# A change to a kernel

A Trainium2 kernel in raw Bass. Each change is traced through the code before it is run; then its result is given, and at the end why.

## The inputs

From the reference program:

~~~python
kernel_name = 'mk_audio_tower_d1_tok_audfeat512_r4_853c15'
~~~

The reference program's inputs, by name, type and shape:

~~~text
x: float32 [8, 64, 1000]
L0_tok_W1: float32 [202, 808]
L0_tok_b1: float32 [808]
L0_tok_W2: float32 [808, 128]
L0_tok_b2: float32 [128]
L0_attn_A: float32 [32, 32]
L0_attn_B: float32 [32, 128]
L0_attn_C: float32 [128, 32]
L0_attn_D: float32 [128]
L0_attn_log_dt: float32 [128]
L0_attn_W_out: float32 [128, 128]
L0_attn_b_out: float32 [128]
L0_ffn_Wuz: float32 [256, 128]
L0_ffn_buz: float32 [256]
L0_ffn_Wwz: float32 [256, 256]
L0_ffn_bwz: float32 [256]
L0_ffn_Wur: float32 [256, 128]
L0_ffn_bur: float32 [256]
L0_ffn_Wwr: float32 [256, 256]
L0_ffn_bwr: float32 [256]
L0_ffn_Wu: float32 [256, 128]
L0_ffn_bu: float32 [256]
L0_ffn_Ww: float32 [256, 256]
L0_ffn_bw: float32 [256]
L0_ffn_Wo: float32 [128, 256]
L0_ffn_bo: float32 [128]
~~~

## The kernel

This version passes the check below. Parts that the changes do not touch are left out, as marked.

~~~python
from contextlib import ExitStack
import concourse.bass as bass
from concourse import mybir
ALU = mybir.AluOpType
ACT = mybir.ActivationFunctionType
F32 = mybir.dt.float32
BF16 = mybir.dt.bfloat16
F16 = mybir.dt.float16
U32 = mybir.dt.uint32
AX = mybir.AxisListType.X
HALF_PI = 1.5707963267948966
TINY = 1e-30
TINY_POWER = 1e-34
# ... lines 14 to 21 left out
W_SCALE = 2.0 ** 8
H_SCALE = 2.0 ** 14
G_SCALE = W_SCALE * H_SCALE
W_CLAMP = 60000.0
OUT_AT, NORM_AT, TRANSPOSE_AT, LOGIT_AT, GATES_AT = 2, 4, 5, 6, 7
def audio_tower(nc, x, W1, b1, W2, b2, A, Bm, C, D, log_dt, W_out, b_out,
                Wuz, buz, Wwz, bwz, Wur, bur, Wwr, bwr, Wu, bu, Ww, bw, Wo, bo, dft, out):
    NB, NC, LEN = x.shape
    KP = dft.shape[0]
    PATCH = 2 * KP
    NS = LEN // PATCH
    NF = PATCH // 2 + 1
    T = NC * NS
    NT = T * NB
    HID = W1.shape[1]
    DM = W2.shape[1]
    N = A.shape[0]
    H = Wwz.shape[0]
    KH = H // 128
    CH = 16
    CT = CH * NB
    NCH = T // CH
    MC = -(-HID // 128)
    ML = HID - 128 * (MC - 1)
    NP = 4
    CP = NC // NP
    PT = CP * NS * NB
    HT = PT // 2
    QS = (-(-PT // CT) + 1) // 2, (PT // CT) // 2
    NG = 2 * NP
    GM = QS[0] * CT
    S0 = -(-NS // 2)
    assert CT == 128 and DM == 128 and KH == 2 and CP * NB == 128 and PT % CT == 0 and HT <= 512 and H == 256
    with ExitStack() as ctx:
        def sb(name, shape, dt=F32):
            return ctx.enter_context(nc.sbuf_tensor(name, shape, dt))
        def sem(name):
            return ctx.enter_context(nc.semaphore(name))
        x_sb = sb("x_sb", [128, NP, LEN])
        dft_sb = sb("dft_sb", [KP, 2, 2, NF])
        ident = sb("ident", [128, 128])
        ident_bf = sb("ident_bf", [128, 128], BF16)
        patT = sb("patT", [KP, 2, PT])
        magT = sb("magT", [NF, NT])
        angT = sb("angT", [NF, NT])
        absre = sb("absre", [NF, PT])
        imag = sb("imag", [NF, NP, PT])
        absim = sb("absim", [NF, NP, PT])
        neghalf = sb("neghalf", [NF, NP, PT])
        re2 = sb("re2", [NF, PT])
        im2 = sb("im2", [NF, PT])
        power = sb("power", [NF, PT])
        denom = sb("denom", [NF, PT])
        rdenom = sb("rdenom", [NF, PT])
        expo_ln = sb("expo_ln", [128, QS[0]])
# ... lines 77 to 82 stand in the diff
        vec_rows = sb("vec_rows", [1, 3, DM])
        ones_row = sb("ones_row", [1, 128])
        ones_sq = sb("ones_sq", [N, N])
        b2_bc = sb("b2_bc", [128, DM])
        bout_bc = sb("bout_bc", [128, DM])
        bo_bc = sb("bo_bc", [128, DM])
# ... lines 89 to 98 left out
        Wout_sb = sb("Wout_sb", [128, DM])
        WoutT = sb("WoutT", [128, DM])
        WDT = sb("WDT", [128, DM])
        C_sb = sb("C_sb", [DM, N])
        WCT = sb("WCT", [N, DM])
        Dcol = sb("Dcol", [DM, 1])
        A_sb = sb("A_sb", [N, N])
        AT = sb("AT", [N, N])
        B_sb = sb("B_sb", [N, DM])
        dtrow = sb("dtrow", [1, DM])
        dtsum = sb("dtsum", [1, 1])
        dtcol = sb("dtcol", [128, 1])
# ... lines 111 to 113 left out
        sqsum = sb("sqsum", [N, 1])
        scale0 = sb("scale0", [N, 1])
# ... lines 116 to 139 left out
        gin = sb("gin", [128, CH, 3, KH * NB])
        gparts = sb("gparts", [128, 3, CH, 3, KH * NB], BF16)
        gres = sb("gres", [128, CH // 2, KH * NB])
        SW = KH * NB
# ... lines 144 to 154 left out
        hchunk = sb("hchunk", [128, KH, CH, NB])
        logit = sb("logit", [128, DM])
        tanh_o = sb("tanh_o", [128, DM])
        sig_o = sb("sig_o", [128, DM])
        res = sb("res", [128, DM])
# ... lines 160 to 167 stand in the diff
        ps_s = [bank(0, N, CT // 2), bank(3, N, CT // 2)]
        ps_p = bank(2, 128, CT)
        ps_x = [bank(1, 128, CT), ps_p]
        ps_o = bank(7, 128, DM)
        x_in = [sem(f"x_in{g}") for g in range(NP)]
        dft_in = sem("dft_in")
        tok_in = sem("tok_in")
        rows_in = sem("rows_in")
        ssm_in = sem("ssm_in")
        gru_in = sem("gru_in")
        consts = sem("consts")
# ... lines 179 to 185 left out
        absre_done = sem("absre_done")
        rden_done = sem("rden_done")
        fold_done = sem("fold_done")
        re_read = sem("re_read")
        im_read = sem("im_read")
        re2_im2 = sem("re2_im2")
        absim_done = sem("absim_done")
        power_done = sem("power_done")
        mag_done = sem("mag_done")
        den_done = sem("den_done")
        tang_done = sem("tang_done")
        atan_done = sem("atan_done")
        sign_done = sem("sign_done")
        ang_done = sem("ang_done")
        su_act = sem("su_act")
        su_dve = sem("su_dve")
        su_pool = sem("su_pool")
        su_pe = sem("su_pe")
        sq_psum = sem("sq_psum")
# ... lines 205 to 259 left out
        logit_done = sem("logit_done")
        tanho_done = sem("tanho_done")
        sigo_done = sem("sigo_done")
        res_done = sem("res_done")
# ... lines 264 to 269 stand in the diff
        def group(n):
            return PT * (n // 2) + (n % 2) * GM, QS[n % 2]
        def msize(m):
            return 128 if m < MC - 1 else ML
        def gate_cols(m):
            return slice(m * NB, (m + 1) * NB)
        HALVES = 2 * NEWTON
        SLOTS, taken = {}, EARLY
        for n in range(NG):
            for m in range(MC):
# ... lines 280 to 284 left out
        for n in (NG - 2, NG - 1):
            for m in range(MC):
                for slot in range(2):
                    if (n, m) >= (NG - 2, SCAN_PIECE) and scanned < CH + SCAN_AHEAD:
                        SCANS[n, m, slot] = scanned
                        scanned += 1
        assert taken == HALVES and (NG - 2, SCAN_PIECE - 1, 0) not in SLOTS
        def newton_bank(i):
            at = [key[0] for key, j in SLOTS.items() if j == i]
            b = 2 if at and (at[0] % 2 or at[0] >= NG - 2) else 7
            return bank(b, N, N), bank(b, N, 2 * N)
        OUT_T = out.rearrange("b t d -> t b d")
        def scan(v, dst):
            return v.tensor_tensor_scan(out=dst, data0=coef[:].rearrange("p s i -> p (s i)"),
                                        data1=addend[:].rearrange("p s i -> p (s i)"), initial=0.0,
                                        op0=ALU.mult, op1=ALU.add)
        block = ctx.enter_context(nc.Block())
# ... lines 302 to 310 stand in the diff
                load(g)
            sp.dma_start(W1_sb[:], W1.rearrange("(k p) h -> p k h", p=NF)).then_inc(tok_in, 16)
            sp.dma_start(W2_sb[:, 0:MC - 1, :],
                         W2[0:128 * (MC - 1), :].rearrange("(m p) d -> p m d", p=128)).then_inc(tok_in, 16)
            sp.dma_start(W2_sb[0:ML, MC - 1, :], W2[128 * (MC - 1):HID, :]).then_inc(tok_in, 16)
            for g, (w, u) in enumerate(((Wwr, Wur), (Wwz, Wuz), (Ww, Wu))):
                sp.dma_start(wnat[:, g, :, :], w.rearrange("(m p) k -> p m k", p=128)).then_inc(gru_in, 16)
                sp.dma_start(wunat[:, g, :, :], u.rearrange("(m p) k -> p m k", p=128)).then_inc(gru_in, 16)
            sp.dma_start(wonat[:], Wo).then_inc(gru_in, 16)
            def store(c):
                sp.wait_ge(res_done, c + 1)
                sp.dma_start(OUT_T[bass.ds(c * CH, CH)], res[:]).then_inc(out_dma, 16)
            with sp.Fori(0, NCH) as c:
                store(c)
            sp.wait_ge(out_dma, 16 * NCH)
        @block.gpsimd
        def _(pool):
            pool.memset(ident[:], 0.0).then_inc(su_pool, 1)
            pool.memset(bias_rows[:], 0.0).then_inc(su_pool, 1)
# ... lines 330 to 343 stand in the diff
            for z in (XY[:].rearrange("p a n -> p (a n)"), Dn[:], negMT[:], AbarT[:], states[:]):
                pool.memset(z, 0.0).then_inc(consts, 1)
            pool.memset(coef[:].rearrange("p a n -> p (a n)"), 0.0).then_inc(consts, 1)
            pool.memset(addend[:].rearrange("p a n -> p (a n)"), 0.0).then_inc(consts, 1)
            pool.memset(hseq[:].rearrange("p a b n -> p (a b n)"), 0.0).then_inc(consts, 1)
            pool.memset(h_hi[:].rearrange("p a n -> p (a n)"), 0.0).then_inc(consts, 1)
            pool.memset(h_lo[:], 0.0).then_inc(consts, 1)
            pool.wait_ge(consts, 1)
# ... lines 352 to 365 stand in the diff
                pool.wait_ge(wT_done, g + 1)
                pool.tensor_scalar(part[0], src, W_CLAMP, -W_CLAMP, ALU.min, ALU.max).then_inc(wp_done, 1)
                pool.wait_ge(wp_done, 4 * g + 1)
                pool.tensor_tensor(wres[:], src, part[0], ALU.subtract).then_inc(wp_done, 1)
                pool.wait_ge(wp_done, 4 * g + 2)
                pool.tensor_copy(part[1], wres[:]).then_inc(wp_done, 1)
                pool.wait_ge(wp_done, 4 * g + 3)
                pool.tensor_tensor(part[2], wres[:], part[1], ALU.subtract).then_inc(wp_done, 1)
                pool.wait_ge(wp_done, 4 * g + 4)
            def tok_head(n):
                nq = group(n)[1]
                if n:
                    pool.wait_ge(y0_read, n)
                pool.wait_ge(out_read, n + 1)
                for q in range(nq):
                    last = pool.tensor_tensor(h1b[:, q, :], h1[:, q, :], bout_bc[:], ALU.add)
                last.then_inc(h1b_done, 1)
                pool.wait_ge(mv_done, n + 1)
                pool.tensor_scalar(var_eps[:, 0:nq], mv[:, 0:nq, 1], EPS, None, ALU.add).then_inc(ve_done, 1)
                pool.wait_ge(ve_done, n + 1)
                pool.tensor_tensor(rstd[:, 0:nq], var_eps[:, 0:nq], expo_ln[:, 0:nq], ALU.pow).then_inc(rstd_done, 1)
            tangent(0)
            fold(0)
            pool.wait_ge(su_act, 5)
            for n in range(1, NG):
                g = (n + 1) // 2
                if n % 2 and g < NP:
                    tangent(g)
                tok_head(n - 1)
# ... lines 395 to 403 stand in the diff
                src = gin[:, s0:s0 + CH // 2, g, :]
                part = [gparts[:, i, s0:s0 + CH // 2, g, :] for i in range(3)]
                pool.wait_ge(gin_done, 6 * c + 2 * g + 2)
                pool.sem_inc(pool_passed, 1)
                pool.tensor_copy(part[0], src).then_inc(gp_chain, 1)
                pool.wait_ge(gp_chain, base + 1)
                pool.tensor_tensor(gres[:], src, part[0], ALU.subtract).then_inc(gp_chain, 1)
                pool.wait_ge(gp_chain, base + 2)
                pool.sem_inc(pool_passed, 1)
                pool.tensor_copy(part[1], gres[:]).then_inc(gp_chain, 1)
                pool.wait_ge(gp_chain, base + 3)
                pool.tensor_tensor(part[2], gres[:], part[1], ALU.subtract).then_inc(gp_chain, 1)
            def post(c):
                pool.wait_ge(mv2_done, c + 1)
                pool.sem_inc(pool_passed, 1)
                pool.tensor_scalar(vare2[:], mv2[:, 1:2], EPS, None, ALU.add).then_inc(ve2_done, 1)
# ... lines 420 to 422 left out
            def copy_states(c, half):
                s0 = half * (CH // 2)
                pool.wait_ge(h_full, CH * c + s0 + CH // 2)
                pool.sem_inc(pool_passed, 1)
                pool.tensor_copy(hchunk[:, :, s0:s0 + CH // 2].rearrange("p k t b -> p t k b"),
                                 hseq[:, s0:s0 + CH // 2, :, 1].rearrange("p t (k b) -> p t k b", k=KH)
                                 ).then_inc(hchunk_done, 1)
            def result(c, first):
                pool.wait_ge(tanho_done, c + 1)
                pool.sem_inc(pool_passed, 1)
                pool.tensor_scalar(sig_o[:], tanh_o[:], 0.5, 0.5, ALU.mult, ALU.add).then_inc(sigo_done, 1)
# ... lines 434 to 437 left out
                pool.tensor_tensor(res[:], sig_o[:], hres[:, bass.ds(c * DM, DM)],
                                   ALU.add).then_inc(res_done, 1)
            def body(c, first, last, first_store=False):
# ... lines 441 to 445 left out
                if not last:
# ... lines 447 to 451 left out
                copy_states(c, 0)
                if not last:
                    pool.wait_ge(c_psum, CH * c + CH // 2)
# ... lines 455 to 460 stand in the diff
            body(1, False, False, True)
            with pool.Fori(2, NCH - 1) as c:
                body(c, False, False)
# ... lines 464 to 467 left out
        def _(act):
# ... lines 469 to 474 left out
            act.dma_start(Wout_sb[:], W_out).then_inc(ssm_in, 16)
            for i, v in enumerate((b2, b_out, bo)):
                act.dma_start(vec_rows[:, i, :], v.rearrange("(a d) -> a d", a=1)).then_inc(ssm_in, 16)
            act.wait_ge(ssm_in, 16 * 9)
            a.activation(dtrow[:], dtrow[:], ACT.Exp).then_inc(su_act, 1)
            def copy_patches(g, h):
                cols = patches(h)[2]
# ... lines 482 to 508 stand in the diff
                    act.wait_ge(nt_psum, i // 2 + 1)
                    a.activation(Dn[0:N, :], ps_nt, ACT.Copy).then_inc(dn_done, 1)
                else:
                    act.wait_ge(nx_psum, i // 2 + 1)
# ... lines 513 to 534 stand in the diff
                copy_patches(1, h)
            def ssm_tanh(c, k):
                act.wait_ge(s_psum, CH * c + k + 1)
                k1 = k % (CH // 2)
                a.activation(states[0:N, k * NB:(k + 1) * NB], ps_s[k // (CH // 2)][:, k1 * NB:(k1 + 1) * NB],
                             ACT.Tanh).then_inc(s_done, 1)
            def copy_weights(i):
                act.wait_ge(su_pe, 4 + i)
                if i < 3:
                    a.activation(wT[:, i, :], bank(WEIGHT_BANKS[i]), ACT.Copy,
                                 scale=W_SCALE * (0.5 if i == 2 else 1.0)).then_inc(wT_done, 1)
                elif i == 3:
                    a.activation(WuT[:, 0:4, :].rearrange("p a d -> p (a d)"), bank(WEIGHT_BANKS[3]), ACT.Copy,
                                 scale=G_SCALE).then_inc(wT_done, 1)
                else:
                    b = WEIGHT_BANKS[4]
                    a.activation(WuT[:, 4:6, :].rearrange("p a d -> p (a d)"), ps[:, b, 0:256], ACT.Copy,
                                 scale=G_SCALE)
                    a.activation(WoT[:].rearrange("p a d -> p (a d)"), ps[:, b, 256:512], ACT.Copy,
                                 scale=1.0 / H_SCALE).then_inc(wT_done, 1)
            def copy_xT(n):
                t0, nq = group(n)
                act.wait_ge(xT_psum, n + 1)
                a.activation(xlnT[:, t0:t0 + nq * CT], ps_row[:, 0:nq * CT], ACT.Copy).then_inc(xT_copied, 1)
# ... lines 559 to 564 left out
            for n in range(NG):
                nt = group(n)[1] * CT
                g = n // 2 + 1
                for m in range(MC):
                    p = MC * n + m
# ... lines 570 to 572 left out
                    a.activation(hid[0:k, p % 2, 0:nt], ps_hid[p % 2][0:k, 0:nt], ACT.Gelu,
                                 bias=biasT[0:k, m:m + 1]).then_inc(gelu_done, 1)
                    serial(n, m, 1)
                    if n and m == XT_PIECE:
                        copy_xT(n - 1)
# ... lines 578 to 588 stand in the diff
                        arctangent(g)
                    if n % 2 == 1 and g + 1 < NP and m in (4, 6):
                        copy_patches(g + 1, m // 2 - 2)
                    if (n, m) in WEIGHTS_AT:
                        copy_weights(WEIGHTS_AT[n, m])
                    if n == NG - 2 and m == SCAN_PIECE - 1:
                        act.wait_ge(c_w_psum, 1)
                        a.activation(WCT[:], bank(3)[0:N, 0:DM], ACT.Copy).then_inc(wct_done, 1)
            def copy_x2T(c):
                act.wait_ge(x2T_psum, c + 1)
                a.activation(x2T[:], ps_p, ACT.Copy).then_inc(x2T_done, 1)
            def copy_gin(c, i, first):
# ... lines 601 to 604 left out
                a.activation(gin[:, :, g, gate_cols(m)],
                             ps_x[i % 2].rearrange("p (t b) -> p t b", b=NB),
                             ACT.Identity, bias=gbias[:, i:i + 1]).then_inc(gin_done, 1)
            copy_x2T(0)
            copy_xT(NG - 1)
# ... lines 610 to 616 left out
            def body(c, out_before, post_next, scan_2, scan_3):
                for j in range(CH):
# ... lines 619 to 628 left out
                    a.activation(addend[:, :, 0], ps_gate[2], ACT.Tanh, scale=1.0 / G_SCALE).then_inc(c_done, 1)
# ... lines 630 to 633 left out
                    if out_before and j == LOGIT_AT + 1:
                        act.wait_ge(logit_done, c)
                        a.activation(tanh_o[:], logit[:], ACT.Tanh, scale=0.5).then_inc(tanho_done, 1)
# ... lines 637 to 643 left out
            a.activation(tanh_o[:], logit[:], ACT.Tanh, scale=0.5).then_inc(tanho_done, 1)
        @block.vector
        def _(dve):
            v = nc.vector
            dve.wait_ge(su_act, 1)
            v.tensor_scalar(dtrow[:], dtrow[:], 1e-4, 1.0, ALU.max, ALU.min).then_inc(su_dve, 1)
            dve.wait_ge(su_dve, 1)
            v.reduce_sum(dtsum[:], dtrow[:], AX).then_inc(su_dve, 1)
            v.transpose(AT[:], A_sb[:]).then_inc(su_dve, 1)
            def copy_patches(g, h):
                cols = patches(h)[2]
# ... lines 655 to 693 stand in the diff
            dve.wait_ge(bf_ident, 3)
            dve.wait_ge(consts, 14)
            for i, src in enumerate((AT, A_sb)):
                v.scalar_tensor_tensor(out=Mt[:, i, :], in0=src[:], scalar=negdt[0:N, :], in1=eye[0:N, :],
                                       op0=ALU.mult, op1=ALU.add).then_inc(su_dve, 1)
            dve.wait_ge(su_dve, 6)
            v.tensor_tensor(sq[:], Mt[:, 0, :], Mt[:, 0, :], ALU.mult).then_inc(su_dve, 1)
# ... lines 701 to 711 stand in the diff
            v.tensor_tensor(bsum[:], biasT[:, MC:MC + 3 * KH], biasT[:, MC + 3 * KH:MC + 6 * KH],
                            ALU.add).then_inc(su_dve, 1)
            dve.wait_ge(su_dve, 12)
            v.tensor_scalar(gbias[:], bsum[:], G_SCALE, None, ALU.mult).then_inc(su_dve, 1)
            v.tensor_scalar(WDT[:], WoutT[:], Dcol[:, 0:1], None, ALU.mult).then_inc(su_dve, 1)
            dve.wait_ge(tok_in, 48)
            v.tensor_scalar(W1_sb[:, 1, :], W1_sb[:, 1, :], 2.0, None, ALU.mult).then_inc(su_dve, 1)
# ... lines 719 to 721 left out
            def residual(n):
# ... lines 723 to 725 left out
                v.tensor_tensor(hres[:, t0:t0 + nq * DM], ps_row[:, 0:nq * DM],
                                h1b[:, 0:nq, :].rearrange("p q d -> p (q d)"), ALU.add).then_inc(y0_read, 1)
            def moments(n):
                nq = group(n)[1]
                dve.wait_ge(out_psum, n + 1)
                dve.wait_ge(su_act, 5)
                if n:
                    dve.wait_ge(h1b_done, n)
                for q in range(nq):
                    last = v.tensor_tensor(h1[:, q, :], ps_out[:, q * DM:(q + 1) * DM], b2_bc[:], ALU.add)
                last.then_inc(out_read, 1)
                dve.wait_ge(out_read, n + 1)
                for q in range(nq):
                    last = v.bn_stats(stats[:, q, :], h1[:, q, :])
                last.then_inc(st_done, 1)
                dve.wait_ge(st_done, n + 1)
                for q in range(nq):
                    last = v.bn_aggr(mv[:, q, :], stats[:, q, :])
                last.then_inc(mv_done, 1)
            def norm(n):
                dve.wait_ge(rstd_done, n + 1)
                for q in range(group(n)[1]):
                    last = v.tensor_scalar(xln[:, q, :], h1[:, q, :], mv[:, q, 0:1], rstd[:, q:q + 1],
                                           ALU.subtract, ALU.mult)
                last.then_inc(xln_done, 1)
            def discretize():
                dve.wait_ge(xy_done, NEWTON)
                v.scalar_tensor_tensor(out=AbarT[0:N, :], in0=XY[0:N, 1, :], scalar=2.0, in1=eye[0:N, :],
                                       op0=ALU.mult, op1=ALU.subtract).then_inc(bar_done, 1)
                dve.wait_ge(b_psum, 1)
                v.tensor_scalar(BbarT[:], bank(2)[:, 0:N], dtcol[:, 0:1], None, ALU.mult).then_inc(bar_done, 1)
            for n in range(NG):
                g = n // 2 + 1
                if n:
                    moments(n - 1)
                if n % 2 == 0 and g < NP:
                    read_spectra(g, 0)
                if n:
                    norm(n - 1)
# ... lines 765 to 772 stand in the diff
                        copy_patches(g + 1, 0)
                    angle(g)
                if n:
                    residual(n - 1)
                if n % 2 == 0 and g < NP:
# ... lines 778 to 785 stand in the diff
                    dve.wait_ge(h2_stored, c)
                v.tensor_tensor(h2[:], ps_p, hres[:, bass.ds(c * DM, DM)], ALU.add).then_inc(h2_done, 1)
            def post_stats(c):
                dve.wait_ge(h2_done, c + 1)
# ... lines 790 to 794 left out
            def post_norm(c):
                dve.wait_ge(rstd2_done, c + 1)
                v.tensor_scalar(x2[:], h2[:], mv2[:, 0:1], rstd2[:, 0:1], ALU.subtract,
                                ALU.mult).then_inc(x2_done, 1)
# ... lines 799 to 805 stand in the diff
                    t = CH * c + j
                    h_prev = hseq[:, (j - 1) % CH, :, 1]
                    dve.wait_ge(r_done, t + 1)
                    v.scalar_tensor_tensor(out=rh_hi[:], in0=tanh_r[:], scalar=1.0, in1=h_prev,
                                           op0=ALU.add, op1=ALU.mult).then_inc(rh_hi_done, 1)
                    v.scalar_tensor_tensor(out=rh[:], in0=tanh_r[:], scalar=1.0, in1=h_prev,
                                           op0=ALU.add, op1=ALU.mult).then_inc(rh_full, 1)
                    dve.wait_ge(rh_full, t + 1)
                    v.tensor_tensor(rh_lo[:], rh[:], rh_hi[:], ALU.subtract).then_inc(rh_lo_done, 1)
                    dve.wait_ge(z_done, t + 1)
                    v.tensor_scalar(zgate[:], tanh_z[:], 0.5, 0.5, ALU.mult, ALU.add).then_inc(zg_done, 1)
                    v.tensor_scalar(coef[:, :, 1], tanh_z[:], -0.5 * H_SCALE, 0.5 * H_SCALE, ALU.mult, ALU.add).then_inc(zh_done, 1)
                    dve.wait_ge(zg_done, t + 1)
                    v.tensor_tensor(addend[:, :, 1], zgate[:], h_prev, ALU.mult).then_inc(zh_done, 1)
# ... lines 820 to 828 left out
                    v.tensor_tensor(h_lo[:], hseq[:, j, :, 1], h_hi[:, :, 1],
                                    ALU.subtract).then_inc(h_lo_done, 1)
                    if not last and j == 0:
                        post_h2(c + 1, False)
                    if not last and j == 1:
                        post_stats(c + 1)
                    if not last and j == 2:
                        post_aggr(c + 1)
                    if not last and j == NORM_AT:
                        post_norm(c + 1)
                    if not first and j == LOGIT_AT:
                        dve.wait_ge(o_psum, c)
                        v.tensor_tensor(logit[:], ps_o, bo_bc[:], ALU.add).then_inc(logit_done, 1)
# ... lines 842 to 846 left out
            v.tensor_tensor(logit[:], ps_o, bo_bc[:], ALU.add).then_inc(logit_done, 1)
        @block.tensor
        def _(pe):
            mm, tr = nc.tensor.matmul, nc.tensor.transpose
# ... lines 851 to 876 stand in the diff
                                  start=k == 0, stop=k == 1)
                last.then_inc(spec_psum, 1)
            def wait_newton(i):
                pe.wait_ge(xy_done if i % 2 else dn_done, i // 2 + 1)
            def newton(i):
# ... lines 882 to 884 left out
                if i % 2 == 0:
                    mm(ps_nt, eye2[:], eye[:], start=True, stop=False)
                    mm(ps_nt, negMT[:], XY[:, 0, :], start=False, stop=True).then_inc(nt_psum, 1)
                else:
                    mm(ps_nx[:, 0:N], XY[:, 1, :], Dn[:], start=True, stop=True)
                    mm(ps_nx[:, N:2 * N], Dn[:], XY[:, 1, :], start=True, stop=True).then_inc(nx_psum, 1)
# ... lines 891 to 914 stand in the diff
            def ssm_step(c, k, first=False):
                if not first:
                    pe.wait_ge(s_done, CH * c + k)
                k0, k1 = (k - 1) % CH, k % (CH // 2)
                mm(ps_s[k // (CH // 2)][:, k1 * NB:(k1 + 1) * NB], AbarT[:], states[:, k0 * NB:(k0 + 1) * NB],
                   start=False, stop=(k1 == CH // 2 - 1), skip_group_check=True).then_inc(s_psum, 1)
            def ssm_out(c, first):
# ... lines 922 to 924 left out
                mm(ps_p, states[0:N, :], WCT[:], start=True, stop=True).then_inc(p_psum, 1)
            def transpose_weights(i):
                b = WEIGHT_BANKS[i]
                if i == 0:
                    pe.wait_ge(gru_in, 16 * 7)
                    pe.wait_ge(re_read, 2 * NP)
                    pe.wait_ge(im_read, 2 * NP)
                if i >= 3:
                    pe.wait_ge(wT_done, i - 2)
                if i < 3:
                    for k in range(KH):
                        for m in range(KH):
                            last = tr(bank(b)[:, k * H + m * 128:k * H + (m + 1) * 128],
                                      wnat[:, i, m, k * 128:(k + 1) * 128], ident[:])
                elif i == 3:
                    for u in range(4):
                        last = tr(bank(b)[:, u * 128:(u + 1) * 128], wunat[:, u // 2, u % 2, :], ident[:])
                else:
                    for u in range(4, 6):
                        tr(bank(b)[:, (u - 4) * 128:(u - 3) * 128], wunat[:, u // 2, u % 2, :], ident[:])
                    for k in range(KH):
                        last = tr(bank(b)[:, 256 + k * 128:384 + k * 128], wonat[:, k * 128:(k + 1) * 128],
# ... lines 947 to 967 left out
            def up(n, m, half):
# ... lines 969 to 971 left out
                feats = (magT, angT)[half]
                last = mm(ps_hid[p % 2][0:k, 0:nq * CT], W1_sb[:, half, m * 128:m * 128 + k],
                          feats[:, t0:t0 + nq * CT], start=half == 0, stop=half == 1)
                if half == 1:
                    last.then_inc(hid_psum, 1)
            def down(n, m):
                nq = group(n)[1]
                p = MC * n + m
# ... lines 980 to 983 left out
                for q in range(nq):
                    last = mm(ps_out[:, q * DM:(q + 1) * DM], hid[0:k, p % 2, q * 128:(q + 1) * 128],
                              W2_sb[0:k, m, :], start=(m == 0 and q == 0), stop=(m == MC - 1),
                              skip_group_check=True)
                if m == MC - 1:
                    last.then_inc(out_psum, 1)
            def transpose_x(n):
                pe.wait_ge(xln_done, n + 1)
                for q in range(group(n)[1]):
                    last = tr(ps_row[:, q * 128:(q + 1) * 128], xln[:, q, :], ident[:])
                last.then_inc(xT_psum, 1)
            def skip(n):
                t0, nq = group(n)
                pe.wait_ge(xT_copied, n + 1)
                for q in range(nq):
# ... lines 999 to 1005 stand in the diff
                shared = n % 2 == 0 and n < NG - 2 and n > 0
                if n % 2 == 0:
                    pe.wait_ge(ang_done, n // 2 + 1)
                for m in range(MC):
# ... lines 1010 to 1017 left out
                    if n % 2 == 0 and g < NP and m in (0, 2):
                        if m == 0 and n:
                            wait_newton(SLOTS[n, 0, 0] - 1)
                        spectra(g, m // 2)
# ... lines 1022 to 1066 left out
            def recur_lo(g, state):
                for m in range(KH):
                    for k in range(KH):
                        last = mm(ps_gate[g][:, gate_cols(m)], w_first[:, g, k, m * 128:(m + 1) * 128],
# ... lines 1071 to 1073 left out
            def output_product(c, k):
                if k == 0:
                    pe.wait_ge(hchunk_done, 2 * c + 2)
                last = mm(ps_o, hchunk[:, k].rearrange("p t b -> p (t b)"), WoT[:, k, :],
# ... lines 1078 to 1180 left out
~~~

## The check

Each version is built for the chip and then run in the instruction-level simulator with its race detector on. The run must end, and the outputs must be finite and agree with the reference within bounds. A version can fail by a data race, a semaphore race, a deadlock, NaN or inf, wrong values, a read of memory that it has not written, or a refusal by the build. The simulator fills memory that was never written with NaN and refuses most reads of bytes that still belong to an earlier tile.

## Change 1, to the kernel above

~~~diff
--- before.py
+++ after.py
@@ -77,6 +77,7 @@
         W1_sb = sb("W1_sb", [NF, 2, HID])
         W2_sb = sb("W2_sb", [128, MC, DM])
         bias_rows = sb("bias_rows", [32, 128])
+        spare = sb("spare", [1, 2])
         biasT = sb("biasT", [128, 32])
         bsum = sb("bsum", [128, 3 * KH])
         gbias = sb("gbias", [128, 3 * KH])
@@ -160,8 +161,12 @@
         ps = ctx.enter_context(nc.psum_tensor("ps", [128, 8, 512], F32))
         def bank(i, p=128, w=512):
             return ps[0:p, i, 0:w]
-        ps_patT = [bank(k, KP) for k in range(2)]
-        ps_re, ps_im = bank(2, NF, HT), bank(3, NF, HT)
+        def ps_patT(k, g, h):
+            return bank(k + (4 if (g, h) == (0, 1) else 0), KP)
+        def ps_re(g, h):
+            return bank(6 if (g, h) == (0, 1) else 2, NF, HT)
+        def ps_im(g, h):
+            return bank(7 if (g, h) == (0, 1) else 3, NF, HT)
         ps_hid = [bank(4), bank(5)]
         ps_out, ps_row = bank(6), bank(7)
         ps_gate = [bank(4 + g, 128, SW) for g in range(3)]
@@ -264,6 +269,8 @@
         out_dma = sem("out_dma")
         def tile(t, g):
             return t[:, PT * g:PT * (g + 1)]
+        def half(t, h):
+            return t[:, h * HT:(h + 1) * HT]
         def patches(h):
             s0, s1 = (0, S0) if h == 0 else (S0, NS)
             return s0, s1, slice(128 * s0, 128 * s1)
@@ -302,9 +309,7 @@
         @block.sync
         def _(sp):
             def load(g):
-                for b in range(NB):
-                    sp.dma_start(x_sb[b * CP:(b + 1) * CP, g, :],
-                                 x[b, CP * g:CP * (g + 1), :]).then_inc(x_in[g], 16)
+                sp.dma_start(x_sb[:, g, :], x[:, CP * g:CP * (g + 1), :]).then_inc(x_in[g], 16)
             load(0)
             sp.dma_start(dft_sb[:], dft).then_inc(dft_in, 16)
             for g in range(1, NP):
@@ -330,14 +335,6 @@
             pool.wait_ge(su_pool, 2)
             pool.affine_select(out=ident[:], in_=ident[:], compare_op=ALU.not_equal, fill=1.0, base=0,
                                pattern=[[-1, 128]], channel_multiplier=1).then_inc(consts, 1)
-            pool.dma_start(bias_rows[0:MC - 1, :],
-                           b1[0:128 * (MC - 1)].rearrange("(m p) -> m p", p=128)).then_inc(rows_in, 16)
-            pool.dma_start(bias_rows[MC - 1:MC, 0:ML],
-                           b1[128 * (MC - 1):HID].rearrange("(m p) -> m p", m=1)).then_inc(rows_in, 16)
-            for i, v in enumerate((bur, buz, bu, bwr, bwz, bw)):
-                r = MC + KH * i
-                pool.dma_start(bias_rows[r:r + KH, :],
-                               v.rearrange("(m p) -> m p", p=128)).then_inc(rows_in, 16)
             pool.memset(ones_row[:], 1.0).then_inc(consts, 1)
             pool.memset(ones_sq[:], 1.0).then_inc(consts, 1)
             pool.memset(expo_ln[:], -0.5).then_inc(consts, 1)
@@ -352,14 +349,25 @@
             pool.tensor_copy(ident_bf[:], ident[:]).then_inc(bf_ident, 1)
             pool.tensor_copy(eye[:], ident[:, 0:N]).then_inc(bf_ident, 1)
             pool.tensor_scalar(eye2[:], ident[:, 0:N], 2.0, None, ALU.mult).then_inc(bf_ident, 1)
+            pool.dma_start(bias_rows[0:MC - 1, :],
+                           b1[0:128 * (MC - 1)].rearrange("(m p) -> m p", p=128)).then_inc(rows_in, 16)
+            pool.dma_start(bias_rows[MC - 1:MC, 0:ML],
+                           b1[128 * (MC - 1):HID].rearrange("(m p) -> m p", m=1)).then_inc(rows_in, 16)
+            for i, v in enumerate((bur, buz, bu, bwr, bwz, bw)):
+                r = MC + KH * i
+                pool.dma_start(bias_rows[r:r + KH, :],
+                               v.rearrange("(m p) -> m p", p=128)).then_inc(rows_in, 16)
             def tangent(g):
-                pool.wait_ge(rden_done, g + 1)
-                pool.wait_ge(absim_done, g + 1)
-                pool.tensor_tensor(absim[:, g, :], absim[:, g, :], rdenom[:], ALU.mult).then_inc(tang_done, 1)
+                for h in range(2):
+                    v = half(absim[:, g, :], h)
+                    pool.wait_ge(rden_done, 2 * g + h + 1)
+                    pool.wait_ge(absim_done, 2 * g + h + 1)
+                    pool.tensor_tensor(v, v, half(rdenom, h), ALU.mult).then_inc(tang_done, 1)
             def fold(g):
-                pool.wait_ge(atan_done, g + 1)
-                pool.tensor_tensor(neghalf[:, g, :], absim[:, g, :], neghalf[:, g, :],
-                                   ALU.subtract).then_inc(fold_done, 1)
+                for h in range(2):
+                    pool.wait_ge(atan_done, 2 * g + h + 1)
+                    pool.tensor_tensor(half(neghalf[:, g, :], h), half(absim[:, g, :], h),
+                                       half(neghalf[:, g, :], h), ALU.subtract).then_inc(fold_done, 1)
             def split_weights(g):
                 src = wT[:, g, :]
                 part = [w.rearrange("p k h -> p (k h)") for w in (w_first[:, g], w_rest[:, 0, g], w_rest[:, 1, g])]
@@ -395,9 +403,10 @@
                 if n % 2 and g < NP:
                     fold(g)
                 if n == NG - 2:
-                    for g in range(3):
-                        split_weights(g)
-            tok_head(NG - 1)
+                    split_weights(0)
+                    split_weights(1)
+                if n == NG - 1:
+                    split_weights(2)
             def split(c, half, g):
                 s0 = half * (CH // 2)
                 base = 24 * c + 12 * half + 4 * g
@@ -455,6 +464,7 @@
                     for g in range(3):
                         split(c + 1, 0, g)
             post(0)
+            tok_head(NG - 1)
             for g in range(3):
                 split(0, 0, g)
             body(0, True, False)
@@ -482,27 +492,32 @@
                 act.wait_ge(patT_psum, 2 * g + h + 1)
                 if g and h == 0:
                     act.wait_ge(spec_psum, 2 * g)
-                a.activation(patT[:, 0, cols], ps_patT[0][:, 0:cols.stop - cols.start],
+                a.activation(patT[:, 0, cols], ps_patT(0, g, h)[:, 0:cols.stop - cols.start],
                              ACT.Copy).then_inc(patT0_copied, 1)
             def abs_re(g, h):
                 act.wait_ge(spec_psum, 2 * g + h + 1)
                 if g and h == 0:
                     act.wait_ge(ang_done, g)
-                a.activation(absre[:, h * HT:(h + 1) * HT], ps_re, ACT.Abs).then_inc(absre_done, 1)
-            def square_re(g):
-                act.wait_ge(absre_done, 2 * g + 2)
-                a.activation(re2[:], absre[:], ACT.Square).then_inc(re2_im2, 1)
-            def square_im(g):
-                act.wait_ge(im_read, 2 * g + 2)
-                a.activation(im2[:], imag[:, g, :], ACT.Square).then_inc(re2_im2, 1)
-            def abs_im(g):
-                a.activation(absim[:, g, :], imag[:, g, :], ACT.Abs).then_inc(absim_done, 1)
+                a.activation(absre[:, h * HT:(h + 1) * HT], ps_re(g, h), ACT.Abs).then_inc(absre_done, 1)
+            def square_re(g, h):
+                act.wait_ge(absre_done, 2 * g + h + 1)
+                a.activation(half(re2, h), half(absre, h), ACT.Square).then_inc(re2_im2, 1)
+            def square_im(g, h):
+                act.wait_ge(im_read, 2 * g + h + 1)
+                a.activation(half(im2, h), half(imag[:, g, :], h), ACT.Square).then_inc(re2_im2, 1)
+            def abs_im(g, h):
+                a.activation(half(absim[:, g, :], h), half(imag[:, g, :], h), ACT.Abs).then_inc(absim_done, 1)
             def magnitude(g):
-                act.wait_ge(power_done, g + 1)
-                a.activation(tile(magT, g), power[:], ACT.Sqrt).then_inc(mag_done, 1)
+                for h in range(2):
+                    act.wait_ge(power_done, 2 * g + h + 1)
+                    a.activation(half(tile(magT, g), h), half(power, h), ACT.Sqrt).then_inc(mag_done, 1)
             def arctangent(g):
-                act.wait_ge(tang_done, g + 1)
-                a.activation(absim[:, g, :], absim[:, g, :], ACT.Arctan).then_inc(atan_done, 1)
+                for h in range(2):
+                    v = half(absim[:, g, :], h)
+                    act.wait_ge(tang_done, 2 * g + h + 1)
+                    a.activation(v, v, ACT.Arctan).then_inc(atan_done, 1)
+            def load_table(f):
+                a.activation(spare[:, 1:2], spare[:, 0:1], f)
             def newton(i):
                 ps_nt, ps_nx = newton_bank(i)
                 if i % 2 == 0:
@@ -513,22 +528,26 @@
                     a.activation(XY[0:N].rearrange("p a n -> p (a n)"), ps_nx, ACT.Copy).then_inc(xy_done, 1)
             for h in range(2):
                 copy_patches(0, h)
+            act.wait_ge(su_pe, 1)
+            a.activation(dtcol[:], bank(3)[:, 0:1], ACT.Copy, scale=1.0 / DM).then_inc(su_act, 1)
+            load_table(ACT.Sqrt)
             for h in range(2):
                 abs_re(0, h)
-            square_re(0)
-            square_im(0)
-            abs_im(0)
+                square_re(0, h)
+                square_im(0, h)
+                abs_im(0, h)
+            magnitude(0)
+            load_table(ACT.Arctan)
             act.wait_ge(su_pe, 3)
-            a.activation(dtcol[:], ps_row[:, 0:1], ACT.Copy, scale=1.0 / DM).then_inc(su_act, 1)
-            magnitude(0)
-            a.activation(WoutT[:], ps_hid[1][:, 0:128], ACT.Copy).then_inc(su_act, 1)
-            a.activation(biasT[:], ps_hid[0][:, 0:32], ACT.Copy).then_inc(su_act, 1)
-            a.activation(b2_bc[:], ps_out[:, 0:DM], ACT.Copy)
-            a.activation(bout_bc[:], ps_out[:, DM:2 * DM], ACT.Copy).then_inc(su_act, 1)
-            a.activation(bo_bc[:], ps_out[:, 2 * DM:3 * DM], ACT.Copy).then_inc(su_act, 1)
+            a.activation(WoutT[:], bank(1)[:, 0:128], ACT.Copy).then_inc(su_act, 1)
+            a.activation(biasT[:], bank(0)[:, 0:32], ACT.Copy).then_inc(su_act, 1)
+            a.activation(b2_bc[:], bank(2)[:, 0:DM], ACT.Copy)
+            a.activation(bout_bc[:], bank(2)[:, DM:2 * DM], ACT.Copy).then_inc(su_act, 1)
+            a.activation(bo_bc[:], bank(2)[:, 2 * DM:3 * DM], ACT.Copy).then_inc(su_act, 1)
             for i in range(EARLY // 2):
                 newton(i)
             arctangent(0)
+            load_table(ACT.Gelu)
             for i in range(EARLY // 2, EARLY):
                 newton(i)
             for h in range(2):
@@ -578,11 +597,15 @@
                     if n % 2 == 0 and g < NP:
                         if m == 1:
                             abs_re(g, 0)
+                        if m == 2:
+                            square_re(g, 0)
+                            square_im(g, 0)
+                            abs_im(g, 0)
                         if m == 3:
                             abs_re(g, 1)
-                            square_re(g)
-                            square_im(g)
-                            abs_im(g)
+                            square_re(g, 1)
+                            square_im(g, 1)
+                            abs_im(g, 1)
                         if m == 4:
                             magnitude(g)
                     if n % 2 == 1 and g < NP and m == 2:
@@ -655,39 +678,42 @@
                 dve.wait_ge(patT_psum, 2 * g + h + 1)
                 if g and h == 0:
                     dve.wait_ge(spec_psum, 2 * g)
-                v.tensor_scalar(patT[:, 1, cols], ps_patT[1][:, 0:cols.stop - cols.start], 0.0, None,
+                v.tensor_scalar(patT[:, 1, cols], ps_patT(1, g, h)[:, 0:cols.stop - cols.start], 0.0, None,
                                 ALU.add).then_inc(patT1_copied, 1)
             def read_spectra(g, h):
                 cols = slice(h * HT, (h + 1) * HT)
                 dve.wait_ge(spec_psum, 2 * g + h + 1)
-                v.tensor_scalar(imag[:, g, cols], ps_im, 0.0, None, ALU.add).then_inc(im_read, 1)
+                v.tensor_scalar(imag[:, g, cols], ps_im(g, h), 0.0, None, ALU.add).then_inc(im_read, 1)
                 dve.wait_ge(absre_done, 2 * g + h + 1)
-                v.tensor_scalar(neghalf[:, g, cols], ps_re, 0.0, HALF_PI, ALU.is_lt, ALU.mult).then_inc(re_read, 1)
-            def add_power(g):
-                dve.wait_ge(re2_im2, 2 * g + 2)
-                v.scalar_tensor_tensor(out=power[:], in0=re2[:], scalar=TINY_POWER, in1=im2[:],
-                                       op0=ALU.max, op1=ALU.add).then_inc(power_done, 1)
+                v.tensor_scalar(neghalf[:, g, cols], ps_re(g, h), 0.0, HALF_PI, ALU.is_lt, ALU.mult).then_inc(re_read, 1)
+            def add_power(g, h):
+                dve.wait_ge(re2_im2, 4 * g + 2 * h + 2)
+                v.scalar_tensor_tensor(out=half(power, h), in0=half(re2, h), scalar=TINY_POWER,
+                                       in1=half(im2, h), op0=ALU.max, op1=ALU.add).then_inc(power_done, 1)
             def denominator(g):
-                dve.wait_ge(mag_done, g + 1)
-                v.scalar_tensor_tensor(out=denom[:], in0=absre[:], scalar=TINY, in1=tile(magT, g),
-                                       op0=ALU.max, op1=ALU.add).then_inc(den_done, 1)
-                dve.wait_ge(den_done, g + 1)
-                v.reciprocal(rdenom[:], denom[:]).then_inc(rden_done, 1)
+                for h in range(2):
+                    dve.wait_ge(mag_done, 2 * g + h + 1)
+                    v.scalar_tensor_tensor(out=half(denom, h), in0=half(absre, h), scalar=TINY,
+                                           in1=half(tile(magT, g), h), op0=ALU.max,
+                                           op1=ALU.add).then_inc(den_done, 1)
+                for h in range(2):
+                    dve.wait_ge(den_done, 2 * g + h + 1)
+                    v.reciprocal(half(rdenom, h), half(denom, h)).then_inc(rden_done, 1)
             def sign(g):
-                dve.wait_ge(absim_done, g + 1)
+                dve.wait_ge(absim_done, 2 * g + 2)
                 v.tensor_scalar(imag[:, g, :].bitcast(U32), imag[:, g, :].bitcast(U32), 0x80000000, None,
                                 ALU.bitwise_and).then_inc(sign_done, 1)
             def angle(g):
                 dve.wait_ge(sign_done, g + 1)
-                dve.wait_ge(fold_done, g + 1)
-                v.scalar_tensor_tensor(out=tile(angT, g).bitcast(U32), in0=neghalf[:, g, :].bitcast(U32),
-                                       scalar=0x7fffffff, in1=imag[:, g, :].bitcast(U32),
-                                       op0=ALU.bitwise_and, op1=ALU.bitwise_or).then_inc(ang_done, 1)
+                for h in range(2):
+                    dve.wait_ge(fold_done, 2 * g + h + 1)
+                    last = v.scalar_tensor_tensor(
+                        out=half(tile(angT, g), h).bitcast(U32), in0=half(neghalf[:, g, :], h).bitcast(U32),
+                        scalar=0x7fffffff, in1=half(imag[:, g, :], h).bitcast(U32),
+                        op0=ALU.bitwise_and, op1=ALU.bitwise_or)
+                last.then_inc(ang_done, 1)
             for h in range(2):
                 copy_patches(0, h)
-            for h in range(2):
-                read_spectra(0, h)
-            add_power(0)
             dve.wait_ge(su_act, 2)
             v.tensor_scalar(negdt[:], dtcol[:], -0.5, None, ALU.mult).then_inc(su_dve, 1)
             dve.wait_ge(su_dve, 4)
@@ -701,11 +727,15 @@
             v.tensor_scalar(negMT[0:N, :], Mt[:, 0, :], -1.0, None, ALU.mult).then_inc(su_dve, 1)
             dve.wait_ge(su_dve, 8)
             v.reduce_sum(sqsum[:], sq[:], AX).then_inc(su_dve, 1)
+            read_spectra(0, 0)
+            add_power(0, 0)
             dve.wait_ge(sq_psum, 1)
-            v.reciprocal(scale0[:], ps_row[0:N, 256:257]).then_inc(su_dve, 1)
+            v.reciprocal(scale0[:], bank(5)[0:N, 0:1]).then_inc(su_dve, 1)
             dve.wait_ge(su_dve, 10)
             v.tensor_scalar(XY[0:N].rearrange("p a n -> p (a n)"), Mt[:].rearrange("p a n -> p (a n)"),
                             scale0[:, 0:1], None, ALU.mult).then_inc(su_dve, 1)
+            read_spectra(0, 1)
+            add_power(0, 1)
             denominator(0)
             sign(0)
             dve.wait_ge(su_act, 4)
@@ -765,8 +795,9 @@
                 if n == NG - 2:
                     discretize()
                 if n % 2 == 0 and g < NP:
+                    add_power(g, 0)
                     read_spectra(g, 1)
-                    add_power(g)
+                    add_power(g, 1)
                 if n % 2 == 1 and g < NP:
                     sign(g)
                     if g + 1 < NP:
@@ -778,8 +809,6 @@
                     denominator(g)
                 if n % 2 == 1 and g + 1 < NP:
                     copy_patches(g + 1, 1)
-            moments(NG - 1)
-            norm(NG - 1)
             def post_h2(c, first):
                 dve.wait_ge(p_psum, c + 1)
                 if not first:
@@ -799,7 +828,9 @@
             post_h2(0, True)
             post_stats(0)
             post_aggr(0)
+            moments(NG - 1)
             post_norm(0)
+            norm(NG - 1)
             residual(NG - 1)
             def body(c, first, last):
                 for j in range(CH):
@@ -851,26 +882,27 @@
             def transposes(g, h):
                 s0, s1, cols = patches(h)
                 if h == 0:
-                    pe.wait_ge(x_in[g], 16 * NB)
-                if 2 * g + h:
+                    pe.wait_ge(x_in[g], 16)
+                if 2 * g + h > 1:
                     pe.wait_ge(patT0_copied, 2 * g + h)
                     pe.wait_ge(patT1_copied, 2 * g + h)
                 for k in range(2):
                     for sg in range(s0, s1):
                         n0 = sg * PATCH + k * KP
-                        last = tr(ps_patT[k][:, (sg - s0) * 128:(sg - s0 + 1) * 128],
+                        last = tr(ps_patT(k, g, h)[:, (sg - s0) * 128:(sg - s0 + 1) * 128],
                                   x_sb[:, g, n0:n0 + KP], ident[:])
                 last.then_inc(patT_psum, 1)
             def spectra(g, h):
                 if h == 0:
                     if g == 0:
                         pe.wait_ge(dft_in, 16)
+                        pe.wait_ge(su_act, 2)
                     pe.wait_ge(patT0_copied, 2 * g + 2)
                     pe.wait_ge(patT1_copied, 2 * g + 2)
-                if 2 * g + h:
+                if 2 * g + h > 1:
                     pe.wait_ge(re_read, 2 * g + h)
                     pe.wait_ge(im_read, 2 * g + h)
-                for part, dst in ((0, ps_re), (1, ps_im)):
+                for part, dst in ((0, ps_re(g, h)), (1, ps_im(g, h))):
                     for k in range(2):
                         v = patT[:, k, :].rearrange("p (s b c) -> p c s b", s=NS, b=NB)
                         last = mm(dst, dft_sb[:, k, part, :], v[:, h * (CP // 2):(h + 1) * (CP // 2)],
@@ -891,24 +923,26 @@
             pe.wait_ge(consts, 1)
             for h in range(2):
                 transposes(0, h)
-            for h in range(2):
-                spectra(0, h)
+            pe.wait_ge(su_dve, 2)
             pe.wait_ge(consts, 14)
-            pe.wait_ge(su_dve, 2)
-            mm(ps_row[:, 0:1], ones_row[:], dtsum[:], start=True, stop=True).then_inc(su_pe, 1)
-            mm(ps_out[:, 0:3 * DM], ones_row[:], vec_rows[:].rearrange("p a d -> p (a d)"),
+            mm(bank(3)[:, 0:1], ones_row[:], dtsum[:], start=True, stop=True).then_inc(su_pe, 1)
+            spectra(0, 0)
+            pe.wait_ge(su_dve, 9)
+            mm(bank(5)[0:N, 0:1], ones_sq[:], sqsum[:], start=True, stop=True).then_inc(sq_psum, 1)
+            spectra(0, 1)
+            pe.wait_ge(re_read, 1)
+            mm(bank(2)[:, 0:3 * DM], ones_row[:], vec_rows[:].rearrange("p a d -> p (a d)"),
                start=True, stop=True).then_inc(su_pe, 1)
             pe.wait_ge(rows_in, 16 * 8)
-            tr(ps_hid[0][:, 0:32], bias_rows[:], ident[0:32, 0:32])
-            tr(ps_hid[1][:, 0:128], Wout_sb[:], ident[:]).then_inc(su_pe, 1)
-            pe.wait_ge(su_dve, 9)
-            pe.wait_ge(su_act, 2)
-            mm(ps_row[0:N, 256:257], ones_sq[:], sqsum[:], start=True, stop=True).then_inc(sq_psum, 1)
-            transposes(1, 0)
+            tr(bank(0)[:, 0:32], bias_rows[:], ident[0:32, 0:32])
+            tr(bank(1)[:, 0:128], Wout_sb[:], ident[:]).then_inc(su_pe, 1)
             pe.wait_ge(su_dve, 11)
+            pe.wait_ge(im_read, 2)
             for i in range(EARLY):
                 newton(i)
-            transposes(1, 1)
+            pe.wait_ge(su_act, 6)
+            for h in range(2):
+                transposes(1, h)
             def ssm_input(c, half):
                 mm(ps_s[half], BbarT[:], xlnT[:, bass.ds(c * CT + half * (CT // 2), CT // 2)], start=True,
                    stop=False, skip_group_check=True)
@@ -999,7 +1033,6 @@
                     last = mm(ps_row[:, q * DM:(q + 1) * DM], xlnT[:, t0 + q * CT:t0 + (q + 1) * CT], WDT[:],
                               start=(q == 0), stop=(q == nq - 1), skip_group_check=True)
                 last.then_inc(y0_psum, 1)
-            pe.wait_ge(su_act, 6)
             pe.wait_ge(su_dve, 15)
             for n in range(NG):
                 g = n // 2 + 1
~~~

### Trace

1. Hunks in order.
- Adds SBUF tensor `spare` [1, 2].
- `ps_patT`, `ps_re`, `ps_im` become functions: (g, h) = (0, 1) uses banks 4/5 and 6/7, all others 0/1 and 2/3.
- Adds helper `half`.
- `load(g)`: one DMA per g, `x_in[g]` reaches 16.
- Pool: eight `bias_rows` DMAs (`rows_in`) move after the `bf_ident` copies.
- Pool `tangent`, `fold` work per half; `rden_done`, `absim_done`, `tang_done`, `atan_done`, `fold_done` count two per g.
- `split_weights(2)` moves to n = NG-1; `tok_head(NG - 1)` moves after `post(0)`.
- ACT: per-half functions, new `load_table`, start-up reordered, constants read from banks 3, 1, 0, 2.
- ACT loop: half 0 squares at m == 2.
- DVE: per-half functions; `read_spectra(0, h)` and `add_power(0, h)` move into the `su_dve` chain; `scale0` reads bank 5.
- DVE: `moments(NG - 1)` and `norm(NG - 1)` move among the post steps.
- PE: relaxed waits for index 1, start-up reordered, `su_act` 6 wait moves ahead of `transposes(1, h)`.

2. The new name `spare`. Who writes `spare[:, 0:1]` before its first read? Every mention of the name:
- `spare = sb("spare", [1, 2])`
- `a.activation(spare[:, 1:2], spare[:, 0:1], f)` inside `load_table`.

The activation writes column 1 and reads column 0, four bytes of partition 0. The Pool memsets in the printed lines cover `ident`, `bias_rows`, `ones_row`, `ones_sq`, `expo_ln`, `XY`, `Dn`, `negMT`, `AbarT`, `states`, `coef`, `addend`, `hseq`, `h_hi`, `h_lo`. The name did not exist before the change, so any writer would have to be an added line of the diff, and no added line has `spare[:, 0:1]` as a destination. Column 0 is therefore never written on any schedule. It is read three times: `load_table(ACT.Sqrt)`, `load_table(ACT.Arctan)`, `load_table(ACT.Gelu)`.

3. Is the first `load_table` reached? ACT order: `copy_patches(0, 0)` waits `patT_psum` 1, `copy_patches(0, 1)` waits 2, then `su_pe` 1.
- PE: `consts` 1, `x_in[0]` 16, `transposes(0, 0)` into banks 0/1 gives `patT_psum` 1. `transposes(0, 1)` has 2g+h = 1, so no wait, and it fills banks 4/5, which nothing has touched: `patT_psum` 2.
- PE then waits `su_dve` 2 (clamp and `reduce_sum`, after `su_act` 1 from the Exp) and `consts` 14. Count of `consts`: `affine_select` 1, three memsets 4, five in the loop 9, `coef`, `addend`, `hseq`, `h_hi`, `h_lo` 14. The count matches.
- The `dtsum` matmul into `bank(3)[:, 0:1]` gives `su_pe` 1; ACT copies `dtcol` (`su_act` 2) and issues `load_table(ACT.Sqrt)`.

No wait on this path depends on anything later, so the read of the unwritten column executes very early, as the fifth compute instruction of ACT (Exp, two patch copies, `dtcol`, then the table load). The value goes only to `spare[:, 1:2]`, which nothing reads, so no output receives the NaN; the fault is the read itself.

4. The merged load. Destination `x_sb[:, g, :]` is [128, LEN]; source `x[:, CP*g:CP*(g+1), :]` is [NB, CP, LEN] with CP*NB = 128. Element counts agree, and the order b*CP + c equals the old placement `b * CP:(b + 1) * CP`. The wait `pe.wait_ge(x_in[g], 16)` matches the single increment. Whether the builder takes two sides of different rank is something the Trainium skill does not say; the SBUF side keeps its partitions in dim 0.

5. The moved bias DMAs. They write `bias_rows` after its memset; `pool.wait_ge(su_pool, 2)` still stands ahead of them. Eight DMAs give 128, and PE waits `rows_in` 16*8 before `tr(bank(0)[:, 0:32], ...)`. Closed by those two waits.

6. Start-up bank reuse on PE.
- Bank 3: `dtcol` read by ACT, then `ps_im(0, 0)` written; `pe.wait_ge(su_act, 2)` in `spectra` orders it.
- Bank 5: `patT(1, 0, 1)` read by DVE, then the `sqsum` matmul; `spectra(0, 0)` waited `patT1_copied` 2.
- Banks 6/7: first written by `spectra(0, 1)`, no earlier reader.
- Bank 2: the `vec_rows` matmul follows `re_read` 1, whose instruction waited `absre_done` 1, so both readers of `ps_re(0, 0)` are finished.
- Banks 0/1: bias and `Wout` transposes follow `patT0_copied` 2 and `patT1_copied` 2. ACT reads them after `su_pe` 3; `transposes(1, h)` follows `su_act` 6 (Exp 1, `dtcol` 2, `WoutT` 3, `biasT` 4, `bout_bc` 5, `bo_bc` 6).
- Early `newton(i)` uses bank 7 when the slot list is empty; `im_read` 2 covers `ps_im(0, 1)`. The slot table and the head of `newton` are left out.

7. Is there a cycle in the start-up? DVE: `su_act` 2, then `su_dve` 4 to 9, `read_spectra(0, 0)` needs `spec_psum` 1 and `absre_done` 1, `add_power(0, 0)` needs `re2_im2` 2. ACT supplies these after `im_read` 1. PE passes `su_dve` 9, gives `sq_psum` 1 and `spec_psum` 2. DVE reaches `su_dve` 11, then `read_spectra(0, 1)`, `add_power(0, 1)` at `re2_im2` 4; ACT `magnitude(0)` gets `power_done` 1 and 2. PE gives `su_pe` 3 after `re_read` 1. Every wait is met in turn.

8. Per-half counts. For g = 1: `square_re(1, 0)` waits `absre_done` 3, `square_im(1, 0)` waits `im_read` 3, `re2_im2` goes 5, 6, and `add_power(1, 0)` waits 4+0+2 = 6; h = 1 waits 8. For g = 3, h = 1: 16 of 16 increments, `power_done`, `mag_done`, `den_done`, `rden_done`, `tang_done`, `atan_done`, `fold_done` end at 8 = 2*3+1+1. `sign(g)` waits `absim_done` 2g+2, after both Abs reads of `imag`; both squares are covered by the earlier `add_power(g, 1)`. In `angle` only the second half increments `ang_done`, on one engine with disjoint columns. The counts hold.

9. Neighbours of `load_table`. The three calls write the same `spare[:, 1:2]` on ACT with no semaphore of their own. ACT passes waits on others between them (`power_done` 2 follows later ACT increments), and the second write comes after the read of step 3 in any case.

10. The tail. DVE: `post_aggr(0)`, `moments(7)`, `post_norm(0)`, `norm(7)`. Pool: `post(0)` waits `mv2_done` 1, then `tok_head(7)` waits `y0_read` 7, `out_read` 8, `mv_done` 8, all supplied by `residual(6)` and `moments(7)`; `norm(7)` waits `rstd_done` 8. ACT has `copy_x2T(0)` before `copy_xT(NG - 1)`, consistent with that order. `split_weights(2)` waits `wT_done` 3; the PE side of the tail is left out.

11. Weighing. The bank reuse closes on the waits of step 6, the counts on step 8, and no cycle appears in the printed lines. The one fault that holds on every schedule is the read of `spare[:, 0:1]`, which no instruction writes, met at `load_table(ACT.Sqrt)` before any spectrum is consumed. A NaN report on the Sqrt result is the second reading of the same event; the repeated write of column 1 comes later. The forecast is a failure on a read of never-written SBUF.

Verdict before the run: it reads memory that it has not written, or goes out of bounds (chance of passing: 7 in 100).

### Result

The version read memory that it had not written, or went out of bounds.

~~~text
RuntimeError: Attempt to read data for sbuf tensor spare (id: 26) accessed memory that's uninitialized
~~~

## Trying a fix

Step 2 found it: the message names `spare`, whose column 0 nothing writes before `load_table` reads it. The repair needs a written source ordered before ACT. `ones_row` qualifies, through `consts` 14 and `su_pe` 1; a new memset would shift the `consts` count.

~~~diff
--- before.py
+++ after.py
@@ -518,5 +518,5 @@
                     a.activation(v, v, ACT.Arctan).then_inc(atan_done, 1)
             def load_table(f):
-                a.activation(spare[:, 1:2], spare[:, 0:1], f)
+                a.activation(spare[:, 1:2], ones_row[:, 0:1], f)
             def newton(i):
                 ps_nt, ps_nx = newton_bank(i)
~~~

The Pool memset of `ones_row` is counted in `consts` 14, which PE awaits before the matmul that gives `su_pe` 1, and ACT awaits that before the first table load. The input 1.0 is finite for Sqrt, Arctan and Gelu. No count or space changes. The remaining risk is the repeated write of `spare[:, 1:2]`, or a fault in the reordered tail, where left-out lines matter. A pass is more likely than not. Chance of passing: 80 in 100.

The patched version passed the check.

The run confirms the new source and the existing order through `su_pe` 1, and the three writes to `spare[:, 1:2]` drew no report. The patch cures the fault and gives up none of the change; column 0 is now unused. "a new memset would shift the `consts` count" holds only for one that increments `consts`. The reordered tail passed only together with the rest; the patched version was not run on a chip.

## Why change 1 failed

The deciding rule comes from the check: an activation's read of float32 SBUF that was never written is refused, whether or not the result is used. Before the change there was no `spare` and no `load_table`, so the question did not arise.

On a chip (not run) the code shows no harm to the output: the stale value goes only to `spare[:, 1:2]`, which nothing reads, so only the checker objects.

The trace in hindsight. Steps 2 and 3 decide the case, and they hold: the first lists the uses of `spare`, the second shows that the first call is reached. The result settles step 4's doubt, since the merged load built, and step 11's alternative of a NaN report. The patched version keeps the three writes that step 9 noted and passed with them. Steps 6 and 10 rested partly on left-out lines (the slot table, the head of `newton`, the PE tail), and step 3's "fifth compute instruction" assumes that the left-out start of ACT holds no compute instruction. Step 7's "ACT supplies these after `im_read` 1" is right only for `re2_im2` 2: PE gives `spec_psum` 1, and `absre_done` 1 needs that count and not `im_read` 1. The order it describes still has no cycle.

To carry over. When a change adds an instruction, even a dummy activation that only preloads a table, check that the bytes it reads have a writer and that the read is ordered after that writer, even if the result is never used.
